# A change to a kernel

A Trainium2 kernel in raw Bass. Each change is traced through the code before it is run; then its result is given, and at the end why.

## The inputs

From the reference program:

~~~python
kernel_name = 'mk_hybrid_d1_jaxref_r4_4eb8dd'
~~~

The reference program's inputs, by name, type and shape:

~~~text
L0_attn_a_x: float32 [4, 1024, 256]
L0_attn_a_Wq: float32 [256, 256]
L0_attn_a_Wk: float32 [256, 256]
L0_attn_a_Wv: float32 [256, 256]
L0_attn_a_Wo: float32 [256, 256]
L0_attn_b_w_qkv: float32 [768, 256]
L0_attn_b_w_fc: float32 [256, 256]
L0_attn_b_b_fc: float32 [256]
L0_attn_b_gamma: float32 [256]
L0_attn_b_beta: float32 [256]
L0_ffn_norm_scale: float32 [256]
L0_ffn_gate_w: float32 [256, 8]
L0_ffn_gate_b: float32 [8]
L0_ffn_mlp1_w: float32 [8, 256, 1024]
L0_ffn_mlp1_b: float32 [8, 1024]
L0_ffn_mlp2_w: float32 [8, 512, 256]
L0_ffn_mlp2_b: float32 [8, 256]
~~~

## The kernel

This version passes the check below. Parts that the changes do not touch are left out, as marked.

~~~python
from contextlib import ExitStack
import concourse.bass as bass
from concourse import mybir
F32 = mybir.dt.float32
BF16 = mybir.dt.bfloat16
I32 = mybir.dt.int32
I16 = mybir.dt.int16
ALU = mybir.AluOpType
ACT = mybir.ActivationFunctionType
AX = mybir.AxisListType
P = 128
B, S, D = 4, 1024, 256
T = B * S
NT = T // P
# ... lines 15 to 21 left out
ROUND = 1.5 * 2 ** 23
# ... lines 23 to 29 left out
E, I = 8, 512
KI = I // P
LIMIT, ALPHA = 7.0, 1.702
MT = 2 * T // P + E - 1
SLOTS = MT * P
def paired(eng, count, body, lead=1):
# ... lines 36 to 58 left out
    def sb(self, name, shape, dt=F32):
        return self.ctx.enter_context(self.nc.sbuf_tensor(self.tag + name, shape, dt))
    def ps(self, name, shape, dt=F32):
        return self.ctx.enter_context(self.nc.psum_tensor(self.tag + name, shape, dt))
    def sem(self, name):
        s = self.ctx.enter_context(self.nc.semaphore(self.tag + name))
        if self.spent is not None:
            assert s.num not in [t.num for t in self.spent], "a spent semaphore is used again"
            self.spent.append(s)
        return s
# ... lines 69 to 79 left out
def project_qkv(nc, mem, g, x_dram, qk_dram):
# ... lines 81 to 101 left out
        mem.sem(s) for s in ("x_f", "st_f", "mv_f", "std_f", "rstd_f", "n_f", "tried"))
# ... lines 103 to 118 left out
    with nc.Block(no_gpsimd_drain=True) as block:
# ... lines 120 to 146 left out
        def _(pool):
            first_constants(pool, g)
            def pads(i):
                at = g["V"][:, 4 * i:4 * (i + 1), :, :, :].rearrange("p u k h c -> p (u k h) c")
                pool.memset(at[:, :, DK:PAD], 0.0).then_inc(pad_done, 1)
                pool.wait_ge(pad_done, i + 1)
                pool.memset(at[:, :, DK:DK + 1], 1.0)
            def step(c, s, first, last):
                for m in range(4):
                    slot = m % 2
                    pool.wait_ge(mid_done, 4 * c + m + 1)
                    pool.tensor_tensor(part[:, s, m, 2], rest[:, slot], part[:, s, m, 1],
                                       ALU.subtract).then_inc(lo_done, 1)
# ... lines 160 to 167 left out
        def _(act):
# ... lines 169 to 180 left out
            def turned(c, s):
                act.wait_ge(t_done, c + 1)
                act.copy(nT[:, s, 1, :], p_t[:, 1, :]).then_inc(nT1_done, 1)
# ... lines 184 to 191 left out
            def step(c, s, first, last):
                for m in range(4):
                    slot = m % 2
# ... lines 195 to 197 left out
                    act.copy(part[:, s, m, 0], p_qk[:, slot, :]).then_inc(hi_done, 1)
                    act.wait_ge(rest_done, 4 * c + m + 1)
                    act.copy(part[:, s, m, 1], rest[:, slot]).then_inc(mid_done, 1)
# ... lines 201 to 211 left out
        def _(dve):
            def statistics(c, s):
                for t in range(4):
                    last = dve.bn_stats(stats[:, t, :], tile_of(g["X"], c * 4 + t))
# ... lines 216 to 226 left out
                    last = dve.tensor_scalar(n[:, s, t, :], tile_of(g["X"], c * 4 + t), mv[:, s, t, 0:1],
                                             rstd[:, s, t:t + 1], ALU.subtract, ALU.mult)
                last.then_inc(n_done, 1)
            def first_maxima(c, slot):
                for k in first_items(c, slot):
                    _, hs, w, place = items[k]
                    dve.wait_ge(first_done, k + 1)
                    dve.tensor_reduce(g["mx"][:, hs[0]:hs[-1] + 1, place],
                                      p_first[:, k % 2, 0:w * len(hs)].rearrange("p (h w) -> p h w", w=w),
                                      AX.X, ALU.max).then_inc(first_read, 1)
# ... lines 237 to 253 left out
                    last = dve.tensor_scalar(n[:, 0, t, :], g["X"][:, t, :], mv[:, 0, t, 0:1],
                                             rstd[:, 0, t:t + 1], ALU.subtract, ALU.mult)
# ... lines 256 to 260 left out
            def step(c, s, first, last):
# ... lines 262 to 266 left out
                for m in range(4):
                    slot = m % 2
# ... lines 269 to 273 left out
                    dve.tensor_tensor(rest[:, slot], p_qk[:, slot, :], part[:, s, m, 0],
                                      ALU.subtract).then_inc(rest_done, 1)
# ... lines 276 to 381 left out
def attend_a(nc, mem, g, qk_dram, o_dram):
    items = sn_items()
    NI = len(items)
    AHEAD = 10
# ... lines 386 to 406 left out
    st_done, exp_done, mask_done, pv_done = (mem.sem(s) for s in ("st_d", "exp_d", "mask_d", "pv_d"))
# ... lines 408 to 411 left out
    def weights(kb, h, q0, q1):
        first = [S * (kb % 3) - P * sum(range(kb % 3)) for kb in range(4)] + [S, S + 4 * P, 2 * S - P, 2 * S + P]
        at = first[kb] - P * kb
# ... lines 415 to 417 left out
    with nc.Block(no_gpsimd_drain=True) as block:
        @block.sync
        def _(sp):
# ... lines 421 to 436 left out
            for m in range(4):
                for half in range(2):
                    sp.wait_ge(g["part_out"][half][m], 32 * (T // 1024))
# ... lines 440 to 461 left out
        def _(pool):
            later_constants(pool, g)
            def step(u, s, first, last):
                for kb in range(QB):
                    pool.wait_ge(exp_done, NS * u + ends[kb])
# ... lines 467 to 472 left out
        def _(act):
            def copy_out(u, c):
# ... lines 475 to 477 left out
                act.copy(OT[c], p_o[:, c, :]).then_inc(o_copied[c], 1)
# ... lines 479 to 482 left out
            def step(u, s):
                first = is_first(u)
                for i, (kb, h, n, a, b) in enumerate(steps):
# ... lines 486 to 488 left out
                    act.activation(weights(kb, slice(h, h + n), a, b),
                                   p_st[:, i % RING, 0:n * (b - a)].rearrange("p (n w) -> p n w", n=n),
                                   ACT.Exp, scale=DK ** -0.5).then_inc(exp_done, 1)
# ... lines 492 to 504 left out
        def _(dve):
# ... lines 506 to 508 left out
            def maxima(u, s):
                for k, (_, hs, w, place) in enumerate(items if u else []):
                    dve.wait_ge(sn_done, NI * (u - 1) + k + 1)
                    dve.tensor_reduce(mx[:, hs[0]:hs[-1] + 1, place],
                                      p_sn[:, (s + k) % RING, 0:w * len(hs)].rearrange("p (h w) -> p h w", w=w),
                                      AX.X, ALU.max).then_inc(sn_read, 1)
# ... lines 515 to 520 left out
                dve.tensor_scalar(mpart[:, 0], mx[:, :, 0:8], -1.0, None, ALU.mult).then_inc(mx_step, 1)
                dve.wait_ge(mx_step, 4 * u + 2)
                dve.scalar_tensor_tensor(out=mrest[:, :, :], in0=mx[:, :, 0:8], scalar=-1.0, in1=mpart[:, 0],
                                         op0=ALU.mult, op1=ALU.subtract).then_inc(mx_step, 1)
# ... lines 525 to 527 left out
                dve.tensor_tensor(mpart[:, 2], mrest[:, :, :], mpart[:, 1], ALU.subtract).then_inc(mp_done, 1)
# ... lines 529 to 531 left out
        def _(pe):
            def scores_by_query(u, s, k):
# ... lines 534 to 542 left out
                for h, qb, k0, kw, col in segments:
                    out = p_sn[:, (s + k) % RING, col:col + kw]
                    diagonal = k0 + kw == (qb + 1) * P
                    mm = pe.matmul(out, Qst[0:ROWS, s, h, qb * P:(qb + 1) * P], Kst[0:ROWS, s, h, k0:k0 + kw],
                                   start=True, stop=True, skip_group_check=True)
                    if diagonal:
                        mm = pe.matmul(p_sn[:, (s + k) % RING, col + kw - P:col + kw], g["identb"][:, :], g["maskb"][:, :],
                                       start=False, stop=True, skip_group_check=True)
                mm.then_inc(sn_done, 1)
            def maxima_by_row(u, s):
                pe.wait_ge(mp_done, u + 1)
                pe.transpose(turned_maxima(s), mpart[:, :, :, :].rearrange("p r h q -> p (r h q)"),
                             g["identb"][:, :]).then_inc(mr_done, 1)
            def scores_by_key(u, s, i):
                kb, h0, n, a, b = steps[i]
                if not (is_first(u) and i < RING):
                    pe.wait_ge(exp_done, NS * u + i + 1 - RING)
                for j in range(n):
                    mm = pe.matmul(p_st[:, i % RING, j * (b - a):(j + 1) * (b - a)],
                                   Kst[0:ROWS + MROWS, s, h0 + j, kb * P:(kb + 1) * P],
                                   Qst[0:ROWS + MROWS, s, h0 + j, a:b], start=True, stop=True, skip_group_check=True)
# ... lines 564 to 586 left out
            def step(u, s):
# ... lines 588 to 590 left out
                count = NI if left >= 2 else NI - AHEAD if left == 1 else 0
                for what in UNIT_ORDER:
                    if what == "s":
                        scores_by_key(u, s, i)
                        i += 1
                        if left == 1 and done == count and i == NS - 6:
                            maxima_by_row(u + 1, (s + 2) % 3)
                    elif what == "q":
                        k = AHEAD + done
                        if k < min(NI, AHEAD + count):
                            scores_by_query(u + 1, (s + 1) % 3, k)
                        elif done < count:
                            scores_by_query(u + 2, (s + 2) % 3, k - NI)
                        done = min(done + 1, count)
# ... lines 605 to 612 left out
def out_rows(nc, mem, g, o_dram, t_dram, acc):
    C = DK + 1
    DEEP, GROUP = 3, 4
# ... lines 616 to 634 left out
        mem.sem(s) for s in ("rows_d", "rec_d", "on_d", "to_d", "onT_d", "px_d", "x_d"))
    st_done, mv_done, root_done, inv_done, coef_done = (
        mem.sem(s) for s in ("st_d", "mv_d", "root_d", "inv_d", "coef_d"))
    n_done, t_done, added, tp_done, tT_done, l_done, x_out = (
        mem.sem(s) for s in ("n_d", "t_d", "added", "tp_d", "tT_d", "l_d", "x_out"))
# ... lines 640 to 646 left out
    def x_of(j):
        return g["X"][:, j, :]
    def turned_rows_of(q):
        b, at = 2 * q // QB, 2 * q % QB * P
        return o_dram[b * HG:(b + 1) * HG, :, at:at + 2 * P].rearrange("u (h c) t -> h c u t", c=PAD)
# ... lines 652 to 656 left out
    with nc.Block(no_gpsimd_drain=True) as block:
        @block.sync
        def _(sp):
# ... lines 660 to 670 left out
            def store(c):
                rows = slice(GROUP * c * P, GROUP * (c + 1) * P)
# ... lines 673 to 677 left out
                sp.dma_start(acc[rows, :].rearrange("(t p) d -> p t d", p=P),
                             g["X"][:, GROUP * c:GROUP * (c + 1), :]).then_inc(x_out, 16)
# ... lines 680 to 692 left out
            sp.dma_start(acc[T:T + P, :], g["X"][:, 0, :]).then_inc(x_out, 16)
# ... lines 694 to 697 left out
        def _(pe):
# ... lines 699 to 730 left out
            def logits(j):
# ... lines 732 to 734 left out
                for k in range(KD):
                    mm = pe.matmul(p_l[:, E * j:E * (j + 1)], tT[:, j % 2, k * P:(k + 1) * P], gw[:, k, :],
                                   start=(k == 0), stop=(k == KD - 1), skip_group_check=True)
# ... lines 738 to 750 left out
        def _(act):
            def out_turned(j):
# ... lines 753 to 755 left out
                act.copy(OnT[:, j % 2, :], p_o[:, 0:D]).then_inc(onT_done, 1)
            def deviations(c):
                at = slice(GROUP * c, GROUP * (c + 1))
                act.wait_ge(mv_done, c + 1)
                act.activation(root[:, 0, at], g["mv"][:, at, 1], ACT.Sqrt, bias=g["eps"][:, :]).then_inc(root_done, 1)
                act.activation(root[:, 1, at], g["mv"][:, at, 1], ACT.Sqrt, bias=g["eps2"][:, :], scale=1.0 + EPS
# ... lines 762 to 769 left out
            def turned(j):
# ... lines 771 to 773 left out
                act.copy(tT[:, j % 2, :], p_t[:, j % 2, 0:D]).then_inc(tT_done, 1)
# ... lines 775 to 786 left out
        def _(dve):
# ... lines 788 to 792 left out
            def attended(j):
# ... lines 794 to 797 left out
                dve.tensor_tensor(On[:, j % 2, :].rearrange("p (u h d) -> p u h d", u=HG, d=DK),
                                  rows[:, :, 0:HG * DK].rearrange("p u (h d) -> p u h d", d=DK),
                                  rec[:, j % 2, :].rearrange("p (u h) -> p u h", u=HG).unsqueeze(3).to_broadcast([P, HG, HG, DK]),
                                  ALU.mult).then_inc(on_done, 1)
            def add(j):
                dve.wait_ge(px_done, j + 1)
                dve.tensor_tensor(x_of(j), p_x[:, j % 2, 0:D], x_of(j), ALU.add).then_inc(x_done, 1)
# ... lines 805 to 814 left out
            def coefficients(c):
                at = slice(GROUP * c, GROUP * (c + 1))
                dve.wait_ge(root_done, 2 * c + 2)
                dve.reciprocal(inv[:, :, at], root[:, :, at]).then_inc(inv_done, 1)
                dve.wait_ge(inv_done, c + 1)
                dve.scalar_tensor_tensor(out=shift[:, at], in0=g["mv"][:, at, 0], scalar=-1.0, in1=inv[:, 0, at],
                                         op0=ALU.mult, op1=ALU.mult).then_inc(coef_done, 1)
                dve.tensor_tensor(inv[:, 1, at], inv[:, 1, at], root[:, 0, at], ALU.mult).then_inc(coef_done, 1)
            def scaled(j):
# ... lines 824 to 829 left out
                dve.scalar_tensor_tensor(out=t_of(j), in0=n_of(j), scalar=inv[:, 1, j:j + 1],
                                         in1=srep[:, :], op0=ALU.mult, op1=ALU.mult).then_inc(t_done, 1)
            for j in range(STEPS):
# ... lines 833 to 838 left out
                if 0 <= j - 2 < NT:
                    add(j - 2)
                    statistics(j - 2)
                if j % GROUP == 2 and 0 <= (j - 6) // GROUP < NT // GROUP:
                    coefficients((j - 6) // GROUP)
                if j % GROUP == 1 and 0 <= (j - 5) // GROUP < NT // GROUP:
                    moments((j - 5) // GROUP)
        @block.gpsimd
        def _(pool):
            for j in range(NT):
                pool.wait_ge(n_done, j + 1)
# ... lines 850 to 868 stand in the diff
    slot_row = mem.sb("slot_row", [P, Q], BF16)
    ramp_tile = mem.sb("ramp_tile", [P, MT, QQ], BF16)
    spread = mem.sb("spread", [P, 2, QQ, P], BF16)
    in_row = mem.sb("in_row", [P, 2, QQ, P], BF16)
    in_tile = mem.sb("in_tile", [P, 2, MT, QQ], BF16)
    marked = mem.sb("marked", [P, 2, MT, QQ], BF16)
    used = mem.sb("used", [P, MT])
    row = mem.sb("row", [P, 2, MT])
    wT = mem.sb("wT", [Q, P])
    diff = mem.sb("diff", [P, 3, NT])
    w = mem.sb("w", [P, 2, NT])
    p_l = g["p_l"]
    p_w = mem.ps("p_w", [P, 512])
    p_c = mem.ps("p_c", [P, 512])
# ... lines 883 to 890 stand in the diff
    with nc.Block(no_gpsimd_drain=True) as block:
        @block.sync
        def _(sp):
            sp.dma_start(g["b1"][:, :, :], g["mlp1_b"]).then_inc(b_in, 16)
            sp.wait_ge(wT_done, 1)
            sp.dma_start(w_dram.rearrange("(q p) o -> q (p o)", p=P), wT[:, :]).then_inc(w_out, 16)
            sp.wait_ge(b_in, 16)
            sp.wait_ge(w_out, 16)
        @block.scalar
        def _(act):
            act.wait_ge(diff_done, 1)
            act.activation(diff[:, 1, :], diff[:, 0, :], ACT.Exp).then_inc(exp_done, 1)
# ... lines 903 to 912 stand in the diff
            count = [0]
            def link(ins):
# ... lines 915 to 921 stand in the diff
            for r in range(2):
                top, place = best[:, r, :], best[:, 2 + r, :]
                link(dve.tensor_reduce(top, L[:, :, :], AX.X, ALU.max))
                link(dve.tensor_tensor(work[:, :, :], L[:, :, :], top.unsqueeze(2).to_broadcast([P, NT, E]), ALU.is_ge))
                link(dve.tensor_tensor(work[:, :, :], work[:, :, :], rev, ALU.mult))
                link(dve.tensor_reduce(place, work[:, :, :], AX.X, ALU.max))
                link(dve.tensor_tensor(oh[:, r], rev, place.unsqueeze(2).to_broadcast([P, NT, E]), ALU.is_equal))
                if r == 0:
                    link(dve.scalar_tensor_tensor(out=L[:, :, :], in0=oh[:, 0], scalar=NEG, in1=L[:, :, :],
                                                  op0=ALU.mult, op1=ALU.add))
            dve.tensor_tensor(picks[:, :, :], oh[:, 0].rearrange("p i e -> p e i"),
# ... lines 933 to 939 stand in the diff
            link(dve.tensor_scalar(diff[:, 2, :], diff[:, 1, :], 1.0, None, ALU.add))
# ... lines 941 to 999 stand in the diff
            dve.tensor_scalar(g["pick"][:, :], coded, 16, 2 * T - 1, ALU.logical_shift_right, ALU.bitwise_and
                              )
            link(dve.tensor_scalar(used[:, :], p_inv[:, 0:MT], 0.5, None, ALU.is_ge))
            dve.wait_ge(token_done, 1)
            link(dve.tensor_tensor(row[:, 0, :], g["token"][:, :], g["spare"][:, :], ALU.subtract))
            link(dve.tensor_tensor(row[:, 1, :], row[:, 0, :], used[:, :], ALU.mult))
            link(dve.tensor_tensor(g["result"][:, :], row[:, 1, :], g["spare"][:, :], ALU.add))
        @block.tensor
        def _(pe):
            pe.wait_ge(picks_done, 1)
# ... lines 1010 to 1029 stand in the diff
                      allow_small_or_imprecise_dtypes=True).then_inc(ramp_done, 1)
            pool.wait_ge(token_done, 1)
            for j in range(2):
                gather_rows(pool, g, t_dram, j)
def square_weights(g):
    return [g["X"][:, NT - 8 + 3 * k:NT - 5 + 3 * k, :] for k in range(KD)], g["X"][:, NT - 2:NT, :]
def load_square_weights(sp, g):
    wn, wfT = square_weights(g)
    w = g["w_qkv"].rearrange("(m k p) d -> k p m d", m=3, p=P)
    for k in range(KD):
# ... lines 1040 to 1049 left out
def experts(nc, mem, g, t_dram, w_dram, acc, spent, ahead):
# ... lines 1051 to 1072 left out
        mem.sem(s) for s in ("tp_d", "tT_d", "g_d", "l_d", "glu_d", "sig_d", "lin_d", "prod_d", "hid_d", "py_d", "yb_d", "y_d"))
    copied_g, copied_l = (mem.sem(s) for s in ("copied_g", "copied_l"))
    with nc.Block(no_gpsimd_drain=True) as block:
# ... lines 1076 to 1084 left out
        def _(pool):
# ... lines 1086 to 1090 left out
            def store(j):
# ... lines 1092 to 1094 left out
                pool.indirect_dma_start(out=acc, out_offset=bass.IndirectOffsetOnAxis(
                    ap=g["result"][:, j:j + 1], axis=0), in_=y[:, j % 2, :], in_offset=None, compute_op=ALU.add
                ).then_inc(y_out, 16)
            for j in range(MT + 4):
                if j < MT:
# ... lines 1100 to 1102 left out
            pool.wait_ge(y_out, 16 * MT)
        @block.tensor
        def _(pe):
# ... lines 1106 to 1113 left out
            def up(j, s, half, bank, copied_done, done, read, first):
# ... lines 1115 to 1117 left out
                for c in range(KI):
                    at = half * I + c * P
                    for k in range(KD):
                        mm = pe.matmul(bank[:, s, c * P:(c + 1) * P], copied[:, s, k, at:at + P],
                                       tT[:, s, k * P:(k + 1) * P], start=(k == 0), stop=(k == KD - 1))
                mm.then_inc(done, 1)
            def expert_of(j):
                return pe.value_load(g["expert"][0:1, bass.ds(j, 1)], min_val=0, max_val=E - 1)
# ... lines 1126 to 1151 left out
            down(MT - 1, 0, expert_of(MT - 1), False)
        @block.scalar
        def _(act):
            def rows(j, s, first):
# ... lines 1156 to 1158 left out
                act.copy(tT[:, s, :], p_t[:, 0:D]).then_inc(tT_done, 1)
            def copy_weights(j, s, first):
                e = act.value_load(g["expert"][0:1, bass.ds(j, 1)], min_val=0, max_val=E - 1)
                for half, read, copied_done in ((0, g_done, copied_g), (1, l_done, copied_l)):
                    if not first:
                        act.wait_ge(read, j - 1)
                    cols = slice(half * I, (half + 1) * I)
                    act.copy(copied[:, s, :, cols], g["w1"][:, bass.ds(e, 1), :, cols].rearrange("p a k n -> p (a k) n")
# ... lines 1167 to 1187 left out
            result(MT - 2, 1, False)
            result(MT - 1, 0, False)
        @block.vector
        def _(dve):
            def result(j, s, e, first):
# ... lines 1193 to 1197 left out
                dve.tensor_tensor(yb[:, s, :], p_y[:, s, 0:D], b2[:, bass.ds(e, 1), :].rearrange("p e n -> p (e n)"),
                                  ALU.add).then_inc(yb_done, 1)
            def expert_of(j):
                return dve.value_load(g["expert"][0:1, bass.ds(j, 1)], min_val=0, max_val=E - 1)
            even = [None]
            def step(j, s, first, last):
                e = dve.value_load(g["expert"][0:1, bass.ds(j, 1)], min_val=0, max_val=E - 1)
                def columns(t):
                    return t[:, s, :].rearrange("p (c n) -> p c n", c=KI)
                def bias(half):
                    return g["b1"][:, bass.ds(e, 1), half * KI:(half + 1) * KI].rearrange("p e c -> p (e c)").unsqueeze(2
                        ).to_broadcast([P, KI, P])
                dve.wait_ge(g_done, j + 1)
                dve.tensor_tensor(columns(glu), columns(p_g), bias(0), ALU.add).then_inc(g_read, 1)
# ... lines 1212 to 1216 left out
                dve.tensor_tensor(columns(lin), columns(p_l), bias(1), ALU.add).then_inc(l_read, 1)
# ... lines 1218 to 1220 left out
                dve.scalar_tensor_tensor(out=lin[:, s, :], in0=lin[:, s, :], scalar=1.0, in1=glu[:, s, :],
                                         op0=ALU.add, op1=ALU.mult).then_inc(prod_done, 1)
# ... lines 1223 to 1226 left out
                dve.tensor_tensor(hid[:, s, :], lin[:, s, :], sig[:, s, :], ALU.mult).then_inc(hid_done, 1)
# ... lines 1228 to 1231 left out
            result(MT - 1, 0, even[0], False)
def layer_b(nc, mem, g, acc_in, t_dram, acc):
# ... lines 1234 to 1253 left out
    p_w = mem.ps("p_w", [P, 2, 512])
# ... lines 1255 to 1258 left out
    RESIDUAL = ({2: (0, 1), 3: (2, 3, 4), 4: (5, 6, 7)}, {2: (0, 1, 2, 3), 3: (4, 5, 6, 7)})
# ... lines 1260 to 1263 left out
    st_done, mv_done, root_done, inv_done, coef_done = (
        [mem.sem(f"{s}{i}") for i in range(3)] for s in ("st_d", "mv_d", "root_d", "inv_d", "coef_d"))
    n_done, nb_done, xb_done, hn_done, hg_done, x2_done, n2_done, xn_done, t_done = (
        mem.sem(s) for s in ("n_d", "nb_d", "xb_d", "hn_d", "hg_d", "x2_d", "n2_d", "xn_d", "t_d"))
    ns_done, pv_done, vs_done = (mem.sem(s) for s in ("ns_d", "pv_d", "vs_d"))
    s_done, m_done, e_done, rec_done, mul_done, h_done = (
        mem.sem(s) for s in ("s_d", "m_d", "e_d", "rec_d", "mul_d", "h_d"))
# ... lines 1271 to 1277 left out
    def x_of(j):
        return g["X"][:, j, :]
# ... lines 1280 to 1285 left out
    def unit(i, b):
        if i == 0:
            return slice(4 * b, 4 * b + 4) if b < 2 else slice(QB * (b - 1), QB * b)
        if i == 1 or b < B - 1:
            return slice(QB * b, QB * (b + 1))
        at = QB * (B - 1) + QB // 2 * (b - B + 1)
        return slice(at, at + QB // 2)
# ... lines 1293 to 1300 left out
    with nc.Block(no_gpsimd_drain=True) as block:
        @block.sync
        def _(sp):
            def load(c):
                sp.dma_start(g["X"][:, 4 * c:4 * c + 4, :],
# ... lines 1306 to 1320 left out
            for c in range(NT // 4):
                rows = slice(4 * c * P, 4 * (c + 1) * P)
# ... lines 1323 to 1326 left out
                sp.dma_start(acc[rows, :].rearrange("(t p) d -> p t d", p=P),
                             g["X"][:, 4 * c:4 * c + 4, :]).then_inc(x_out, 16)
            sp.dma_start(acc[T:T + P, :], g["X"][:, 0, :]).then_inc(x_out, 16)
# ... lines 1330 to 1333 left out
        def _(pool):
            def add_bias(j):
                pool.wait_ge(w_done, IT * (j // QB) + 4)
                pool.tensor_tensor(n_of(j), n_of(j), bias[:, :], ALU.add).then_inc(nb_done, 1)
            def add_beta(j):
                pool.wait_ge(n_done, j + 1)
                pool.tensor_tensor(x_of(j), x_of(j), bet[:, :], ALU.add).then_inc(xb_done, 1)
            def times_gamma(j):
                pool.wait_ge(hn_done, j + 1)
                pool.tensor_tensor(h_of(j), h_of(j), gam[:, :], ALU.mult).then_inc(hg_done, 1)
            def add_normal(j):
                pool.wait_ge(n2_done, j + 1)
                pool.tensor_tensor(x_of(j), x_of(j), h_of(j), ALU.add).then_inc(xn_done, 1)
# ... lines 1347 to 1370 left out
        def _(act):
            def deviations(i, b):
                act.wait_ge(mv_done[i], b + 1)
                at = unit(i, b)
                var = g[("mv", "mv2", "mv")[i]][:, at, 1]
                act.activation(root[:, i, at], var, ACT.Sqrt, bias=g["eps"][:, :]).then_inc(root_done[i], 1)
# ... lines 1377 to 1392 left out
            def keys(b, i):
# ... lines 1394 to 1397 left out
                act.copy(gT[:, 0, half * 512:(half + 1) * 512], p_w[:, 0, :]).then_inc(wa_read, 1)
# ... lines 1399 to 1414 left out
            def turned_rows(p):
# ... lines 1416 to 1418 left out
                act.copy(turned_to(p), turned_in(p)).then_inc(tT_done, 1)
# ... lines 1420 to 1489 left out
        def _(dve):
# ... lines 1491 to 1497 left out
            def moments(i, b):
                dve.wait_ge(st_done[i], b + 1)
                at = unit(i, b)
                for j in range(at.start, at.stop):
                    ins = dve.bn_aggr(g[("mv", "mv2", "mv")[i]][:, j, :], g["st6"][:, j, :])
                ins.then_inc(mv_done[i], 1)
            def coefficients(i, b):
                at = unit(i, b)
                if i < 2:
                    dve.wait_ge(root_done[i], b + 1)
                    dve.reciprocal(inv[:, i, at], root[:, i, at]).then_inc(inv_done[i], 1)
                else:
                    dve.wait_ge(root_done[2], 2 * b + 2)
                    dve.reciprocal(inv[:, 2:4, at], root[:, 2:4, at]).then_inc(inv_done[2], 1)
                dve.wait_ge(inv_done[i], b + 1)
                if i == 2:
                    dve.tensor_tensor(inv[:, 3, at], inv[:, 3, at], root[:, 2, at], ALU.mult).then_inc(coef_done[2], 1)
                dve.scalar_tensor_tensor(out=shift[:, i, at], in0=g[("mv", "mv2", "mv")[i]][:, at, 0], scalar=-1.0,
                                         in1=inv[:, i, at], op0=ALU.mult, op1=ALU.mult).then_inc(coef_done[i], 1)
            def column_sums(b):
# ... lines 1518 to 1520 left out
                dve.tensor_tensor(nsum_rep[:, :, :], nsum[:, b % 2, :, 0:1].to_broadcast([P, KD, P]),
                                  nsum[:, b % 2, :, 1:2].to_broadcast([P, KD, P]), ALU.add).then_inc(ns_done, 1)
            def keys(b, i):
# ... lines 1524 to 1527 left out
                dve.tensor_copy(gT[:, 1, half * 512:(half + 1) * 512], p_w[:, 1, :]).then_inc(wd_read, 1)
# ... lines 1529 to 1531 left out
            def maximum(j):
                s = j % 2
                dve.wait_ge(s_done, j + 1)
                dve.tensor_reduce(small[:, s, 0:1], p_s[:, s], AX.XY, ALU.max, negate=True).then_inc(m_done, 1)
# ... lines 1536 to 1539 left out
            def weight_sum(j):
                s = j % 2
                dve.wait_ge(rec_done, j + 1)
                dve.tensor_tensor(small[:, s, 4:5], small[:, s, 2:3], small[:, s, 3:4], ALU.mult).then_inc(mul_done, 1)
            def attended(j):
# ... lines 1545 to 1551 left out
                dve.scalar_tensor_tensor(out=h_of(j), in0=vsum[:, b % 2, :], scalar=small[:, j % 2, 4:5], in1=n_of(j),
                                         op0=ALU.mult, op1=ALU.add).then_inc(h_done, 1)
# ... lines 1554 to 1556 left out
            def residual(j):
                dve.wait_ge(hg_done, j + 1)
                dve.wait_ge(xb_done, j + 1)
                dve.tensor_tensor(x_of(j), h_of(j), x_of(j), ALU.add).then_inc(x2_done, 1)
# ... lines 1561 to 1563 left out
            def scaled(j):
# ... lines 1565 to 1567 left out
                dve.scalar_tensor_tensor(out=t_of(j), in0=h_of(j), scalar=inv[:, 3, j:j + 1],
                                         in1=srep[:, :], op0=ALU.mult, op1=ALU.mult).then_inc(t_done, 1)
# ... lines 1570 to 1582 left out
            for b in range(B):
                last, back, front = QB * (b - 2), QB * (b - 1), QB * (b + 1)
                for q in range(QB):
# ... lines 1586 to 1598 left out
                    tiles = RESIDUAL[early].get(q, ()) if b >= 1 else ()
                    for i in tiles:
# ... lines 1601 to 1603 left out
                    for i in tiles:
# ... lines 1605 to 1663 left out
        def _(pe):
# ... lines 1665 to 1674 left out
            def turn(b, i):
# ... lines 1676 to 1678 left out
                for c in range(4):
                    mm = pe.transpose(p_w[:, i % 2, c * P:(c + 1) * P],
                                      n_of(QB * b + 4 * half + c)[:, k * P:(k + 1) * P], g["ident"][:, :])
                mm.then_inc(w_done, 1)
            def keys(b, i):
# ... lines 1684 to 1686 left out
                for k in range(KD):
                    mm = pe.matmul(p_w[:, i % 2, :], Mw[:, k, ko * P:(ko + 1) * P],
                                   nT[:, b % 2, k, half * 512:(half + 1) * 512], start=(k == 0), stop=(k == KD - 1))
                mm.then_inc(w_done, 1)
            def value_sum(b):
# ... lines 1692 to 1696 left out
                for k in range(KD):
                    mm = pe.matmul(p_v, nsum_rep[:, k, :], Nw[:, k, :], start=(k == 0), stop=(k == KD - 1),
                                   skip_group_check=True)
# ... lines 1700 to 1725 left out
            def logits(j):
                p = j // 2
                pe.wait_ge(tT_done, p + 1)
                for i in range(2):
                    for k in range(KD):
                        mm = pe.matmul(p_l[:, E * (j + i):E * (j + i + 1)],
                                       turned_to(p)[:, (2 * i + k) * P:(2 * i + k + 1) * P], gw[:, k, :],
                                       start=(k == 0), stop=(k == KD - 1), skip_group_check=True)
                mm.then_inc(l_done, 1)
            pe.wait_ge(g["wb_in"], 64)
            for i in range(2):
                if i:
                    pe.wait_ge(ww_read, 2)
                for k in range(KD):
                    for e in range(KD):
                        lhs = wn[e][:, 2 * i, k * P:(k + 1) * P]
                        rhs = wn[e][:, 1, :] if i == 0 else wfT[:, e, :]
                        mm = pe.matmul(p_w[:, k, 0:D], lhs, rhs, start=(e == 0), stop=(e == KD - 1))
# ... lines 1744 to 1778 left out
            logits(last + QB - 2)
            for i in range(0, QB, 2):
                turn_rows(back + i)
                if i:
                    logits(back + i - 2)
            logits(NT - 2)
def constants(mem, g):
    g["ident"] = mem.sb("ident", [P, P])
    g["identb"] = mem.sb("identb", [P, P], BF16)
# ... lines 1788 to 1797 stand in the diff
    g["spare"] = mem.sb("spare", [P, MT])
    g["set_done"], g["ident_done"], g["eps_done"] = (mem.sem(s) for s in ("set_done", "ident_done", "eps_done"))
def first_constants(pool, g):
    done = 0
    def made(ins):
        nonlocal done
        done += 1
        ins.then_inc(g["set_done"], 1)
    made(pool.memset(g["ident"][:, :], 0.0))
    pool.memset(g["eps"][:, :], EPS).then_inc(g["eps_done"], 1)
    made(pool.memset(g["identb"][:, :], 0.0))
    made(pool.memset(g["maskb"][:, :], 0.0))
    pool.wait_ge(g["set_done"], done)
    pool.affine_select(out=g["ident"][:, :], in_=g["ident"][:, :], compare_op=ALU.not_equal, fill=1.0, base=0,
                       pattern=[[-1, P]], channel_multiplier=1).then_inc(g["ident_done"], 1)
    pool.affine_select(out=g["identb"][:, :], in_=g["identb"][:, :], compare_op=ALU.not_equal, fill=1.0, base=0,
                       pattern=[[-1, P]], channel_multiplier=1).then_inc(g["ident_done"], 1)
# ... lines 1815 to 1820 stand in the diff
    pool.wait_ge(g["set_done"], 3 + 4)
    pool.affine_select(out=g["beforem"][:, :], in_=g["beforem"][:, :], compare_op=ALU.is_ge, fill=0.0, base=0,
                       pattern=[[-1, P]], channel_multiplier=1)
    for name, base, by_row, step, count in (("rev", E, 0, -1, E), ("ramp", 0, 0, 1, P), ("spare", T, 1, 0, MT)):
        pool.iota(g[name][:, :], pattern=[[step, count]], base=base, channel_multiplier=by_row,
                  allow_small_or_imprecise_dtypes=True)
    pool.iota(g["code"][:, :], pattern=[[P, 2 * NT]], base=2 * P * 2 * NT, channel_multiplier=1)
def program(nc, a, out):
    g = dict(a)
    qk_dram = nc.dram_tensor("qk_parts", [2, U, 3 * DK, HG, S], BF16).ap()
    o_dram = nc.dram_tensor("o_rows", [U, P, S], F32).ap()
    t_dram = nc.dram_tensor("t_rows", [T, D], F32).ap()
    w_dram = nc.dram_tensor("pick_weights", [2 * T, 1], F32).ap()
    x_dram = nc.dram_tensor("x_rows", [T + P, D], F32).ap()
    with ExitStack() as whole:
        keep = Mem(nc, whole)
        g["X"] = keep.sb("X", [P, NT, D])
# ... lines 1838 to 1862 left out
        g["token"] = keep.sb("token", [P, MT], I32)
        g["result"] = keep.sb("result", [P, MT], I32)
        g["pick"] = keep.sb("pick", [P, MT], I32)
        g["expert"] = keep.sb("expert", [P, MT], I32)
        g["wt"] = keep.sb("wt", [P, MT])
# ... lines 1868 to 1885 left out
def laid_out(inputs):
# ... lines 1887 to 1893 left out
    return {
        "x": v["attn_a_x"].reshape(T, D),
        "WqT": by_dim(v["attn_a_Wq"].T), "WkT": by_dim(v["attn_a_Wk"].T), "WvT": c(v["attn_a_Wv"].T), "WoT": c(v["attn_a_Wo"].T),
        "w_qkv": c(v["attn_b_w_qkv"]), "w_fcT": c(v["attn_b_w_fc"].T),
# ... lines 1898 to 1903 left out
def kernel(**inputs):
# ... lines 1905 to 1910 left out
    out = nc.dram_tensor("out", (T + P, D), F32, kind="ExternalOutput").ap()
    program(nc, aps, out)
    r = run_bass_kernel_spmd(nc, [{f"in_{k}": a for k, a in arrays.items()}], core_ids=[0])
    return r.results[0]["out"][:T].reshape(B, S, D)
~~~

## The check

Each version is built for the chip and then run in the instruction-level simulator with its race detector on. The run must end, and the outputs must be finite and agree with the reference within bounds. A version can fail by a data race, a semaphore race, a deadlock, NaN or inf, wrong values, a read of memory that it has not written, or a refusal by the build. The simulator fills memory that was never written with NaN and refuses most reads of bytes that still belong to an earlier tile. The race detector takes semaphore waits and drains, with what follows from them, as order. Queue order serves between TensorE's matmuls and transposes, except in the row-tile case below; on another engine it does not order a compute instruction's write after an earlier compute instruction's read, whatever the distance. It also counts as data races, when nothing orders them, two engines on one PSUM bank and 32-partition quadrant, reads included; two matmuls from different row tiles of one tiling mode into one bank and quadrant; and two Pool instructions in which different Q7 cores both read or both write the same 16 partitions, the cores being counted from each operand's start partition. A wait on an engine's compute instruction covers its earlier compute instructions. Most reads of SBUF or PSUM bytes last written under another tensor's name are refused, padding included.

## Change 1, to the kernel above

~~~diff
--- before.py
+++ after.py
@@ -850,19 +850,19 @@
                 pool.tensor_tensor(x_of(j), x_of(j), n_of(j), ALU.add).then_inc(added, 1)
 def rank(nc, mem, g, t_dram, w_dram):
     Q = 2 * NT
-    QQ = 8
+    QQ = 16
+    BOUNDS = (0, 8, 24, 40, 56, 64)
+    GROUPS = len(BOUNDS) - 1
     L = mem.sb("L", [P, NT, E])
-    work = mem.sb("work", [P, NT, E])
+    work = mem.sb("work", [P, NT, E], BF16)
     oh = mem.sb("oh", [P, 2, NT, E])
     chosen = mem.sb("chosen", [P, 2, NT, E])
     best = mem.sb("best", [P, 4, NT])
     picks = mem.sb("picks", [P, E, NT], BF16)
-    so_far = mem.sb("so_far", [P, E, NT], BF16)
+    so_far = mem.sb("so_far", [P, E + 1, NT], BF16)
     cum = mem.sb("cum", [P, E, NT])
-    upto = mem.sb("upto", [P, E + 1])
     cnt = mem.sb("cnt", [P, 5, E])
-    tiles = mem.sb("tiles", [P, MT, E])
-    fslot = mem.sb("fslot", [P, MT])
+    passed = mem.sb("passed", [P, E], BF16)
     slot = mem.sb("slot", [P, Q])
     whole_tile = mem.sb("whole_tile", [P, Q])
     slot_tile = mem.sb("slot_tile", [P, Q], BF16)
@@ -883,8 +883,8 @@
     p_e = mem.ps("p_e", [P, 512])
     p_inv = mem.ps("p_inv", [P, 512])
     chain, = (mem.sem(s) for s in ("chain",))
-    diff_done, exp_done, picks_done, far_done, counts_done = (
-        mem.sem(s) for s in ("diff_d", "exp_d", "picks_d", "far_d", "cnt_d"))
+    diff_done, exp_done, picks_done, far_done, counts_done, passed_done, expert_done = (
+        mem.sem(s) for s in ("diff_d", "exp_d", "picks_d", "far_d", "cnt_d", "passed_d", "expert_d"))
     b_in, ramp_done, slots_done, spread_done, row_done, tile_done, mark_done, inv_done, token_done = (
         mem.sem(s) for s in ("b_in", "ramp_d", "slots_d", "spread_d", "row_d", "tile_d", "mark_d", "inv_d", "token_d"))
     w_done, wt_done, wT_done, w_out = (mem.sem(s) for s in ("w_d", "wt_d", "wT_d", "w_out"))
@@ -903,10 +903,11 @@
             act.wait_ge(wt_done, 1)
             act.copy(wT[:, :], p_w[0:Q, 0:P]).then_inc(wT_done, 1)
             act.wait_ge(slots_done, 1)
-            for k in range(Q // QQ):
+            for k in range(GROUPS):
+                n = BOUNDS[k + 1] - BOUNDS[k]
                 if k >= 2:
                     act.wait_ge(row_done, k - 1)
-                act.copy(spread[:, k % 2], slot_row[:, QQ * k:QQ * (k + 1)].unsqueeze(2).to_broadcast([P, QQ, P])
+                act.copy(spread[:, k % 2, 0:n], slot_row[:, BOUNDS[k]:BOUNDS[k + 1]].unsqueeze(2).to_broadcast([P, n, P])
                          ).then_inc(spread_done, 1)
         @block.vector
         def _(dve):
@@ -915,7 +916,7 @@
                 count[0] += 1
                 ins.then_inc(chain, 1)
                 dve.wait_ge(chain, count[0])
-            dve.memset(upto[:, 0:1], 0.0)
+            dve.memset(so_far[:, 0, :], 0.0)
             link(dve.tensor_tensor(L[:, :, :], p_l[:, 0:NT * E].rearrange("p (i e) -> p i e", e=E),
                                    g["gb"][:, :].unsqueeze(1).to_broadcast([P, NT, E]), ALU.add))
             rev = g["rev"][:, :].unsqueeze(1).to_broadcast([P, NT, E])
@@ -933,7 +934,7 @@
                               oh[:, 1].rearrange("p i e -> p e i"), ALU.add).then_inc(picks_done, 1)
             dve.tensor_tensor(diff[:, 0, :], best[:, 1, :], best[:, 0, :], ALU.subtract).then_inc(diff_done, 1)
             dve.wait_ge(picks_done, 1)
-            dve.tensor_tensor_scan(so_far[:, :, :].rearrange("p e i -> p (e i)"), g["ones"][:, 0:E * NT],
+            dve.tensor_tensor_scan(so_far[:, 1:E + 1, :].rearrange("p e i -> p (e i)"), g["ones"][:, 0:E * NT],
                                    picks[:, :, :].rearrange("p e i -> p (e i)"), 0.0, ALU.mult, ALU.add
                                    ).then_inc(far_done, 1)
             dve.wait_ge(exp_done, 1)
@@ -941,59 +942,57 @@
             link(dve.reciprocal(w[:, 0, :], diff[:, 2, :]))
             dve.tensor_tensor(w[:, 1, :], w[:, 0, :], diff[:, 1, :], ALU.mult).then_inc(w_done, 1)
             dve.wait_ge(counts_done, 1)
-            link(dve.tensor_copy(upto[:, 1:E + 1], p_e[:, 0:E]))
-            link(dve.tensor_tensor(cnt[:, 0, :], upto[:, 1:E + 1], upto[:, 0:E], ALU.subtract))
-            link(dve.tensor_scalar(cnt[:, 0, :], cnt[:, 0, :], 1.0 / P, 0.5 - 0.5 / P, ALU.mult, ALU.add))
-            link(dve.tensor_scalar(cnt[:, 0, :], cnt[:, 0, :], ROUND, None, ALU.add))
-            link(dve.tensor_scalar(cnt[:, 1, :], cnt[:, 0, :], ROUND, None, ALU.subtract))
+            link(dve.tensor_scalar(cnt[:, 0, :], p_e[:, 0:E], 1.0 / P, 0.5 - 0.5 / P, ALU.mult, ALU.add))
+            link(dve.tensor_scalar(cnt[:, 1, :], cnt[:, 0, :], ROUND, ROUND, ALU.add, ALU.subtract))
             link(dve.tensor_tensor_scan(cnt[:, 2, :], g["ones"][:, 0:E], cnt[:, 1, :], 0.0, ALU.mult, ALU.add))
             link(dve.tensor_tensor(cnt[:, 3, :], cnt[:, 2, :], cnt[:, 1, :], ALU.subtract))
-            link(dve.scalar_tensor_tensor(out=cnt[:, 4, :], in0=cnt[:, 3, :], scalar=float(P), in1=upto[:, 0:E],
+            link(dve.scalar_tensor_tensor(out=cnt[:, 4, :], in0=cnt[:, 3, :], scalar=float(P), in1=p_e[:, 2 * E:3 * E],
                                           op0=ALU.mult, op1=ALU.subtract))
+            dve.tensor_scalar(passed[:, :], cnt[:, 2, :], float(T), g["spare"][:, 0:1], ALU.add, ALU.is_le
+                              ).then_inc(passed_done, 1)
             link(dve.tensor_tensor(cum[:, :, :], p_c[:, 0:E * NT].rearrange("p (e i) -> p e i", e=E),
                                    cnt[:, 4, :].unsqueeze(2).to_broadcast([P, E, NT]), ALU.add))
-            for r in range(2):
-                dve.tensor_tensor(chosen[:, r], oh[:, r], cum[:, :, :].rearrange("p e i -> p i e"), ALU.mult
-                                  ).then_inc(chain, 1)
-            count[0] += 2
-            dve.wait_ge(chain, count[0])
+            link(dve.tensor_tensor(chosen[:, :, :, :], oh[:, :, :, :],
+                                   cum[:, :, :].rearrange("p e i -> p i e").unsqueeze(1).to_broadcast([P, 2, NT, E]), ALU.mult))
             link(dve.tensor_reduce(slot[:, :], chosen[:, :, :, :].rearrange("p r i e -> p (r i) e"), AX.X, ALU.add))
             link(dve.tensor_scalar(whole_tile[:, :], slot[:, :], 1.0 / P, 0.5 / P - 0.5, ALU.mult, ALU.add))
-            link(dve.tensor_scalar(whole_tile[:, :], whole_tile[:, :], ROUND, None, ALU.add))
-            link(dve.tensor_scalar(whole_tile[:, :], whole_tile[:, :], ROUND, None, ALU.subtract))
-            dve.scalar_tensor_tensor(out=slot_row[:, :], in0=whole_tile[:, :], scalar=-float(P), in1=slot[:, :],
+            link(dve.tensor_scalar(slot_tile[:, :], whole_tile[:, :], ROUND, ROUND, ALU.add, ALU.subtract))
+            dve.scalar_tensor_tensor(out=slot_row[:, :], in0=slot_tile[:, :], scalar=-float(P), in1=slot[:, :],
                                      op0=ALU.mult, op1=ALU.add).then_inc(slots_done, 1)
-            link(dve.tensor_copy(slot_tile[:, :], whole_tile[:, :]))
             dve.wait_ge(ramp_done, 1)
+            def at(k):
+                return slice(BOUNDS[k], BOUNDS[k + 1]), k % 2, BOUNDS[k + 1] - BOUNDS[k]
             def tiles_of(k):
-                at, s = slice(QQ * k, QQ * (k + 1)), k % 2
+                picks_at, s, n = at(k)
                 if k >= 2:
                     dve.wait_ge(mark_done, k - 1)
-                dve.tensor_tensor(in_tile[:, s], slot_tile[:, at].unsqueeze(1).to_broadcast([P, MT, QQ]),
-                                  ramp_tile[:, :, :], ALU.is_equal).then_inc(tile_done, 1)
+                dve.tensor_tensor(in_tile[:, s, :, 0:n], slot_tile[:, picks_at].unsqueeze(1).to_broadcast([P, MT, n]),
+                                  ramp_tile[:, :, 0:n], ALU.is_equal).then_inc(tile_done, 1)
             def rows_of(k):
+                picks_at, s, n = at(k)
                 dve.wait_ge(spread_done, k + 1)
-                dve.tensor_tensor(in_row[:, k % 2], spread[:, k % 2], g["ramp"][:, :].unsqueeze(1).to_broadcast([P, QQ, P]),
+                dve.tensor_tensor(in_row[:, s, 0:n], spread[:, s, 0:n], g["ramp"][:, :].unsqueeze(1).to_broadcast([P, n, P]),
                                   ALU.is_equal).then_inc(row_done, 1)
             def marks_of(k):
-                at, s = slice(QQ * k, QQ * (k + 1)), k % 2
-                dve.wait_ge(tile_done, k + 1)
-                dve.tensor_tensor(marked[:, s], in_tile[:, s], g["marks"][:, at].unsqueeze(1).to_broadcast([P, MT, QQ]),
-                                  ALU.mult).then_inc(mark_done, 1)
-            tiles_of(0)
-            tiles_of(1)
-            for k in range(Q // QQ):
+                picks_at, s, n = at(k)
                 if k >= 2:
                     dve.wait_ge(inv_done, k - 1)
+                dve.wait_ge(tile_done, k + 1)
+                dve.tensor_tensor(marked[:, s, :, 0:n], in_tile[:, s, :, 0:n],
+                                  g["marks"][:, picks_at].unsqueeze(1).to_broadcast([P, MT, n]), ALU.mult
+                                  ).then_inc(mark_done, 1)
+            tiles_of(0)
+            for k in range(GROUPS):
                 marks_of(k)
+                if k == 0:
+                    tiles_of(1)
                 rows_of(k)
-                if k + 2 < Q // QQ:
+                if k + 2 < GROUPS:
                     tiles_of(k + 2)
-            link(dve.tensor_tensor(tiles[:, :, :], g["ramp"][:, 0:MT].unsqueeze(2).to_broadcast([P, MT, E]),
-                                   cnt[:, 2, :].unsqueeze(1).to_broadcast([P, MT, E]), ALU.is_ge))
-            link(dve.tensor_reduce(fslot[:, :], tiles[:, :, :], AX.X, ALU.add))
-            link(dve.tensor_scalar(g["expert"][:, :], fslot[:, :], float(E - 1), None, ALU.min))
-            dve.wait_ge(inv_done, Q // QQ)
+                if k == 0:
+                    dve.wait_ge(expert_done, 1)
+                    dve.tensor_scalar(g["expert"][0:1, :], p_e[0:1, 2 * P:2 * P + MT], float(E - 1), None, ALU.min)
+            dve.wait_ge(inv_done, GROUPS)
             coded = p_inv[:, 0:MT].bitcast(I32)
             dve.tensor_scalar(g["token"][:, :], coded, 16, T - 1, ALU.logical_shift_right, ALU.bitwise_and
                               ).then_inc(token_done, 1)
@@ -1010,20 +1009,28 @@
             pe.matmul(p_c[:, 0:E * NT], g["beforem"][:, :], picks[:, :, :].rearrange("p e i -> p (e i)"),
                       start=True, stop=False)
             pe.wait_ge(far_done, 1)
-            pe.matmul(p_e[:, 0:E], g["onesb"][:, :], so_far[:, :, NT - 1], start=True, stop=True)
-            pe.matmul(p_c[:, 0:E * NT], g["onesb"][:, :], so_far[:, :, :].rearrange("p e i -> p (e i)"),
+            pe.matmul(p_e[:, 0:E], g["onesb"][:, :], so_far[:, 1:E + 1, NT - 1], start=True, stop=False, skip_group_check=True)
+            pe.matmul(p_e[:, 0:E], g["minusb"][:, :], so_far[:, 0:E, NT - 1], start=False, stop=True, skip_group_check=True)
+            pe.matmul(p_e[:, 2 * E:3 * E], g["onesb"][:, :], so_far[:, 0:E, NT - 1], start=True, stop=True,
+                      skip_group_check=True)
+            pe.matmul(p_c[:, 0:E * NT], g["onesb"][:, :], so_far[:, 1:E + 1, :].rearrange("p e i -> p (e i)"),
                       start=False, stop=True).then_inc(counts_done, 1)
             pe.wait_ge(w_done, 1)
             pe.transpose(p_w[0:Q, 0:P], w[:, :, :].rearrange("p r i -> p (r i)"), g["ident"][:, :]
                          ).then_inc(wt_done, 1)
-            for q in range(Q):
-                k, i, s = q // QQ, q % QQ, q // QQ % 2
-                if i == 0:
-                    pe.wait_ge(mark_done, k + 1)
-                    pe.wait_ge(row_done, k + 1)
-                mm = pe.matmul(p_inv[:, 0:MT], in_row[:, s, i, :], marked[:, s, :, i], start=(q == 0), stop=(q == Q - 1))
-                if i == QQ - 1:
-                    mm.then_inc(inv_done, 1)
+            pe.wait_ge(passed_done, 1)
+            for e in range(E):
+                mm = pe.matmul(p_e[0:1, 2 * P:2 * P + MT], passed[:, e:e + 1], g["identb"][:, 0:MT],
+                               start=(e == 0), stop=(e == E - 1), skip_group_check=True)
+            mm.then_inc(expert_done, 1)
+            for k in range(GROUPS):
+                pe.wait_ge(mark_done, k + 1)
+                pe.wait_ge(row_done, k + 1)
+                for q in range(BOUNDS[k], BOUNDS[k + 1]):
+                    i = q - BOUNDS[k]
+                    mm = pe.matmul(p_inv[:, 0:MT], in_row[:, k % 2, i, :], marked[:, k % 2, :, i],
+                                   start=(q == 0), stop=(q == Q - 1))
+                mm.then_inc(inv_done, 1)
         @block.gpsimd
         def _(pool):
             pool.iota(ramp_tile[:, :, :], pattern=[[1, MT], [0, QQ]], base=0, channel_multiplier=0,
@@ -1788,10 +1795,11 @@
     g["maskb"] = mem.sb("maskb", [P, P], BF16)
     g["beforem"] = mem.sb("beforem", [P, P], BF16)
     g["onesb"] = mem.sb("onesb", [P, P], BF16)
+    g["minusb"] = mem.sb("minusb", [P, P], BF16)
     g["ones"] = mem.sb("ones", [P, E * NT])
     g["eps"] = mem.sb("eps", [P, 1])
     g["eps2"] = mem.sb("eps2", [P, 1])
-    g["rev"] = mem.sb("rev", [P, E])
+    g["rev"] = mem.sb("rev", [P, E], BF16)
     g["ramp"] = mem.sb("ramp", [P, P], BF16)
     g["code"] = mem.sb("code", [P, 2 * NT], I16)
     g["marks"] = g["code"][:, :].bitcast(BF16)
@@ -1815,6 +1823,7 @@
     pool.affine_select(out=g["maskb"][:, :], in_=g["maskb"][:, :], compare_op=ALU.is_ge, fill=NEG, base=0,
                        pattern=[[-1, P]], channel_multiplier=1)
 def later_constants(pool, g):
+    pool.memset(g["minusb"][:, :], -1.0)
     for name, value in (("beforem", -1.0), ("onesb", 1.0),
                         ("ones", 1.0), ("eps2", EPS * EPS)):
         pool.memset(g[name][:, :], value).then_inc(g["set_done"], 1)
~~~

### Trace

1. Hunks in order.
- Sizes: QQ 8→16, BOUNDS (0,8,24,40,56,64), GROUPS = 5. `work` becomes BF16, `so_far` gets row 0, `passed` is new, and `upto`, `tiles`, `fslot` go.
- Semaphores `passed_done`, `expert_done` are new.
- ACT: `spread` is filled by variable groups.
- DVE: memset of `so_far[:, 0, :]`; scan into rows 1..8; counts read straight from `p_e`; fused ROUND; one `chosen` instruction; `slot_tile` written directly; regrouped loop; `g["expert"]` written on row 0 only.
- PE: three matmuls into `p_e[:, 0:24]`, eight into `p_e[0:1, 256:327]`, regrouped `p_inv` matmuls.
- Constants: `minusb` is new, `rev` is BF16, and a Pool memset has no increment.

2. Numbers: NT = 32, E = 8, Q = 64, MT = 71. Growth: `spread` and `in_row` 4096→8192 B each, `in_tile` and `marked` 2272→4544 B each, `ramp_tile` +1136 B, `minusb` +256 B, `so_far` +64 B. Removed: 2272 + 284 + 36 B, and 512 B from `work`. The net is about +10.8 KiB. Lines 1838 to 1862 hold other allocations, so no total can be formed.

3. Are two more semaphores safe with the `spent` assertion? The calls that pass `spent` are in lines left out. Nothing printed shows a clash or a shortage.

4. Is `minusb` ordered before PE? The memset precedes the four `set_done` memsets. `pool.wait_ge(g["set_done"], 3 + 4)` covers it, since a wait on an engine's compute instruction covers its earlier compute instructions. The total stays 7 because it adds no increment. The write happens in `attend_a`, whole block, before `rank`.

5. `rev` holds 8..1 and `work` holds 0, 1 or 8..1, all exact in BF16. `place` and `top` go to FP32 `best`, and the comparison `is_ge` still reads FP32 L. The iota call already carries `allow_small_or_imprecise_dtypes=True`, as used for BF16 `ramp`. First-index ties are kept.

6. `so_far`: does PE read row 0 after its memset? The memset is older on DVE than the scan carrying `far_done`, and PE waits `far_done` 1. Scan values reach at most 64 per partition, exact in BF16. The scan output has 8·32 = 256 elements, matching `ones` and `picks`.

7. `p_e[:, 0:8]`: ones times rows 1..8 (`start=True`), then minus ones times rows 0..7 (`start=False`), giving each expert's count. `p_e[:, 16:24]` starts a group in the same bank. Per the Trainium skill's PSUM page, that clears has_written bits but not data, and the first group is already complete, so its sums stay. The latter equals the former `upto[:, 0:E]`. The `p_c` group is in another bank, and `counts_done` sits on the last matmul; matmuls complete in order.

8. Ceiling: count 0 gives 0.496→0, 1 gives 0.504→1, 128 gives 1.496→1. Does fusing add ROUND and subtract ROUND lose the rounding? The Trainium skill's VectorE page gives FP32 internal compute, one FP32 ALU per slice, so the intermediate is still rounded to an integer. `slot_tile` gets 0..70 and is exact in BF16; slot 127 gives 0.496→0. `slot_row` is then 0..127, exact.

9. `cnt[:, 4]` = 128·`cnt[:, 3]` − `p_e[:, 16:24]`: one PSUM input only. It is linked, so DVE has finished with `p_e` before `passed` begins.

10. `passed`: `spare[p] = T + p` from its iota (base T, multiplier 1, step 0). Thus (cnt2 + T) <= T + p means cnt2[e] <= p. `spare` is FP32 [P,1], legal as a pointer scalar beside an immediate. It was made in `attend_a`, before later signalled Pool work.

11. Expert matmuls: lhsT [128,1], rhs `identb[:, 0:71]`, both BF16, out [1,71] in columns 256..326. out[t] = sum over e of `passed[t, e]`, the same count as the old ramp comparison. `start` at e = 0 and accumulation afterwards are in one open group, with no other `p_e` write between. Does it collide with DVE on the bank? DVE reads `p_e` next only after `expert_done` 1, when PE has gone on to `p_inv`. Result 8 past the end is clipped to 7.

12. Only row 0 of `g["expert"]` is written. All printed readers (PE, ACT, DVE `value_load`) use `g["expert"][0:1, ...]`. The unsignalled write is covered by the later waited chain on DVE.

13. `chosen`: the in1 view has free dims (2, step 0), (32, step 1), (8, step 32), three free dims; out and oh are contiguous [P,2,32,8]. `attended` in `out_rows` builds operands of the same rank. Both oh halves were linked, and `cum` too. The chain count rises by one with its own wait, so removing the += 2 is consistent.

14. Groups on DVE. `tiles_of(0)`, then k = 0: marks (tile_done 1), `tiles_of(1)`, rows (spread_done 1), `tiles_of(2)` after mark_done 1, overwriting in_tile slot 0 already read. Then `expert_done`: PE needs `w_done` and `passed_done`, both issued earlier by DVE, so no cycle.
- k = 2: marks waits inv_done 1, protecting `marked` slot 0 and also `in_row` slot 0 in the following rows call. ACT's third fill waits row_done 1 before reusing `spread` slot 0.
- k = 3 waits inv_done 2, k = 4 waits 3 and uses n = 8 of slot 0. The final wait is inv_done 5, and PE gives five.
- ACT: its wT copy waits `wt_done`, whose transpose PE issues before the `passed_done` wait. No loop.

15. PE: q runs 0..63 once, `start` at 0, `stop` at 63; i = q − BOUNDS[k] stays below n. Each read of `in_row` and `marked` was written for that group: for k = 1, 16 columns, for k = 4, columns 0..7. No stale column is read. `marked[:, s, :, i]` has 71 elements at step 16, along the partition.

16. `ramp_tile` iota writes [71,16] completely and `ramp_done` is awaited before `tiles_of`. `ramp_tile[:, :, 0:n]` and the `slot_tile` broadcast have shape [P,71,n]. `in_tile`·`marks` still multiplies by exactly 0 or 1, so the decoded bit patterns are unchanged.

17. Weighing: no fault appears in order, arithmetic or operands. The riskiest new access is the reuse of bank `p_e` for the expert row, closed by `link` on `cnt[:, 4]` before `passed_done` and by `dve.wait_ge(expert_done, 1)`. What remains is SBUF space and semaphore numbering in unseen lines. The forecast is a pass.

Verdict before the run: it passes the check (chance of passing: 82 in 100).

### Result

The version passed the check. It also gave the right result on a Trainium2 chip.

## Why change 1 passed

A near version failed with a data race:

~~~text
PsumBankConflict: PSUM bank conflict (core 0): PE WRITE(r1_p_w) and the earlier Activation READ(r1_p_w) both use PSUM bank 1, partitions 0-31, and nothing orders them: the earlier instruction is Activation instruction #907 and engine PE is only synchronized with Activation instructions through #906.
Prior Instruction I-11128 : ACT TensorCopy wait:S[r1_wt_d]>=1 out=[dt.float32@r1_wT_set:[[128, 64], [1, 128]]] in=[dt.float32@r1_p_w_set:[[512, 64], [1, 128]]]  update:S[r1_wT_d]++1
[cut]
~~~

From that version to this one:

~~~diff
--- before.py
+++ after.py
@@ -946,9 +946,9 @@
             link(dve.tensor_scalar(cnt[:, 1, :], cnt[:, 0, :], ROUND, ROUND, ALU.add, ALU.subtract))
             link(dve.tensor_tensor_scan(cnt[:, 2, :], g["ones"][:, 0:E], cnt[:, 1, :], 0.0, ALU.mult, ALU.add))
-            dve.tensor_scalar(passed[:, :], cnt[:, 2, :], float(T), g["spare"][:, 0:1], ALU.add, ALU.is_le
-                              ).then_inc(passed_done, 1)
             link(dve.tensor_tensor(cnt[:, 3, :], cnt[:, 2, :], cnt[:, 1, :], ALU.subtract))
             link(dve.scalar_tensor_tensor(out=cnt[:, 4, :], in0=cnt[:, 3, :], scalar=float(P), in1=p_e[:, 2 * E:3 * E],
                                           op0=ALU.mult, op1=ALU.subtract))
+            dve.tensor_scalar(passed[:, :], cnt[:, 2, :], float(T), g["spare"][:, 0:1], ALU.add, ALU.is_le
+                              ).then_inc(passed_done, 1)
             link(dve.tensor_tensor(cum[:, :, :], p_c[:, 0:E * NT].rearrange("p (e i) -> p e i", e=E),
                                    cnt[:, 4, :].unsqueeze(2).to_broadcast([P, E, NT]), ALU.add))
@@ -992,5 +992,5 @@
                 if k == 0:
                     dve.wait_ge(expert_done, 1)
-                    dve.tensor_scalar(g["expert"][0:1, :], p_w[0:1, 2 * P:2 * P + MT], float(E - 1), None, ALU.min)
+                    dve.tensor_scalar(g["expert"][0:1, :], p_e[0:1, 2 * P:2 * P + MT], float(E - 1), None, ALU.min)
             dve.wait_ge(inv_done, GROUPS)
             coded = p_inv[:, 0:MT].bitcast(I32)
@@ -1021,5 +1021,5 @@
             pe.wait_ge(passed_done, 1)
             for e in range(E):
-                mm = pe.matmul(p_w[0:1, 2 * P:2 * P + MT], passed[:, e:e + 1], g["identb"][:, 0:MT],
+                mm = pe.matmul(p_e[0:1, 2 * P:2 * P + MT], passed[:, e:e + 1], g["identb"][:, 0:MT],
                                start=(e == 0), stop=(e == E - 1), skip_group_check=True)
             mm.then_inc(expert_done, 1)
~~~

The easiest place to break is the PSUM bank that takes the eight expert-row matmuls. Here they write `p_e[0:1, 2 * P:2 * P + MT]`. DVE reads that bank twice beforehand: `p_e[:, 0:E]`, and `p_e[:, 2 * E:3 * E]` for `cnt[:, 4, :]`. Both are inside `link(...)`, so DVE waits for each to finish before it issues `passed`, and PE waits `pe.wait_ge(passed_done, 1)`. The next DVE read follows `dve.wait_ge(expert_done, 1)`.

The near version wrote the row into `p_w`. ACT's `act.copy(wT[:, :], p_w[0:Q, 0:P])` reads that bank after `wt_done`, and PE had waited only for `passed_done`, a DVE signal that says nothing of that copy. The message names this pair: the PE write against Activation #907, with PE synchronized only through #906. Different columns do not help. The rule, in the message, the check and the Trainium skill's PSUM page, is per bank and 32-partition quadrant.

Changing the bank alone would not do. With `passed` issued before the `cnt[:, 4, :]` read of `p_e`, nothing would hold PE back from that read; this mixture was not run. Moving `passed` below the linked read supplies the order.

The trace in hindsight. The forecast was right. Steps 9 and 11 decided it: the linked `cnt[:, 4]` read ends DVE's use of `p_e` before `passed_done`, and `expert_done` guards the next read. Recounted: growth 14192 B less 3104 B is 11088 B, about 10.8 KiB, before 16 B each for `passed` and `rev` that cancel; columns 256 to 326 are 71; five groups give `inv_done` 5. Steps 2 and 3 left space and semaphore numbering open because of left-out lines; the build and pass settle both. Step 14 noted ACT's `wT` copy only for deadlock, which suffices here since no later matmul in `rank` writes `p_w`.

To carry over. When a change puts a new matmul output into spare columns of a PSUM bank already in use, list every other engine's earlier reads and writes of that bank in the same quadrants, and check that what PE waits on before the matmul comes after each of them.
